# A change to a kernel

A Trainium2 kernel in Tile. Each change is traced through the code before it is run; then its result is given, and at the end why.

## The inputs

The reference program's inputs, by name, type and shape:

~~~text
x: float32 [625, 1024]
src: int32 [20000]
dst: int32 [20000]
edge_type_2: int32 [20000]
L0_gnn_ln_weight: float32 [1024]
L0_gnn_W_rel: float32 [2, 1024, 286]
L0_gnn_W_root: float32 [1024, 286]
L0_gnn_conv_bias: float32 [286]
L0_gnn_wo_weight: float32 [286, 1024]
L0_ffn_rW: float32 [1024, 8]
L0_ffn_rb: float32 [8]
L0_ffn_W1: float32 [8, 1024, 256]
L0_ffn_b1: float32 [8, 256]
L0_ffn_W2: float32 [8, 256, 1024]
L0_ffn_b2: float32 [8, 1024]
L0_ffn_sW1: float32 [2, 1024, 256]
L0_ffn_sb1: float32 [2, 256]
L0_ffn_sW2: float32 [2, 256, 1024]
L0_ffn_sb2: float32 [2, 1024]
~~~

## The kernel

This version passes the check below. Parts that the changes do not touch are left out, as marked.

~~~python
from contextlib import ExitStack
import concourse.bass as bass
import concourse.tile as tile
from concourse import mybir
from concourse._compat import with_exitstack
from concourse.masks import make_identity
F32 = mybir.dt.float32
F16 = mybir.dt.float16
BF16 = mybir.dt.bfloat16
I32 = mybir.dt.int32
I16 = mybir.dt.int16
AF = mybir.ActivationFunctionType
ALU = mybir.AluOpType
AX = mybir.AxisListType
N = 625
D = 1024
E = 20000
R = 2
F = 286
H = 256
NE = 8
NS = 2
TP = 125
NT = N // TP
# ... lines 25 to 41 stand in the diff
NM2 = NH2 + 1
NQ = NJ - NM2
YB = 1024
HS = 64
QS = 32
NM = 5
FK = 96
NFK = 3
HK = H // 128
LN_EPS = 1e-5
T5_EPS = 1e-6
@with_exitstack
def dense_kernel(
    ctx: ExitStack,
    tc: tile.TileContext,
    x: bass.AP,
    src: bass.AP,
    dst: bass.AP,
    edge_type: bass.AP,
    ln_w: bass.AP,
    W_rel: bass.AP,
    W_root: bass.AP,
    conv_bias: bass.AP,
    wo: bass.AP,
    rW: bass.AP,
# ... lines 67 to 76 left out
):
    nc = tc.nc
    const = ctx.enter_context(tc.tile_pool(name="const", bufs=1))
    big = ctx.enter_context(tc.tile_pool(name="big", bufs=1))
    small = ctx.enter_context(tc.tile_pool(name="small", bufs=3))
    rows = ctx.enter_context(tc.tile_pool(name="rows", bufs=3))
    wts = ctx.enter_context(tc.tile_pool(name="wts", bufs=2))
    psum = ctx.enter_context(tc.tile_pool(name="psum", bufs=1, space=bass.MemoryType.PSUM))
    def ps_acc(name):
        return psum.tile([128, 512], F32, tag="acc", name=name, bufs=5)
    def ps_mm(name):
        return psum.tile([128, 512], F32, tag="mm", name=name, bufs=3)
    def bcast_rows(v, parts):
        return bass.AP(tensor=v.tensor, offset=v.offset, ap=[[0, parts], [1, v.shape[0]]])
    src_i = const.tile([EP, EC], I32, name="src_i")
    dst_i = const.tile([EP, EC], I32, name="dst_i")
    ety_i = const.tile([EP, EC], I32, name="ety_i")
    nc.sync.dma_start(src_i, src.rearrange("(p c) -> p c", p=EP))
    nc.scalar.dma_start(dst_i, dst.rearrange("(p c) -> p c", p=EP))
    nc.sync.dma_start(ety_i, edge_type.rearrange("(p c) -> p c", p=EP))
# ... lines 97 to 113 left out
    gnn = ExitStack()
    gbig = gnn.enter_context(tc.tile_pool(name="gbig", bufs=1))
    oneh = gnn.enter_context(tc.tile_pool(name="oneh", bufs=5))
    grow = gnn.enter_context(tc.tile_pool(name="grow", bufs=2))
    wg = gbig.tile([128, KD, R + 1, F], F32, name="wg")
    for r in range(R):
        nc.scalar.dma_start(wg[:, :, r, :], W_rel[r].rearrange("(k p) f -> p k f", p=128))
    nc.scalar.dma_start(wg[:, :, R, :], W_root.rearrange("(k p) f -> p k f", p=128))
# ... lines 122 to 133 left out
    KEYS = R * N
    iota = const.tile([128, KEYS], F16, name="iota")
    nc.gpsimd.iota(iota, pattern=[[1, KEYS]], base=0, channel_multiplier=0,
                   allow_small_or_imprecise_dtypes=True)
# ... lines 138 to 140 left out
    nc.gpsimd.iota(lower, pattern=[[1, NE], [-1, NE]], base=0, channel_multiplier=0,
                   allow_small_or_imprecise_dtypes=True)
    nc.vector.tensor_scalar(lower, lower, 0.0, None, op0=ALU.is_gt)
    srcf = const.tile([EP, EC], F32, name="srcf")
    nc.vector.tensor_copy(srcf, src_i)
    key = const.tile([EP, EC], F32, name="key")
    nc.vector.scalar_tensor_tensor(key, ety_i, float(N), dst_i, op0=ALU.mult, op1=ALU.add)
    def rsqrt(v, scale, eps, name):
        c = small.tile([TP, 4], F32, tag="rsq", name=name)
        nc.vector.tensor_scalar(c[:, 0:1], v, scale, eps, op0=ALU.mult, op1=ALU.add)
        nc.scalar.activation(c[:, 1:2], c[:, 0:1], AF.Sqrt)
        nc.vector.reciprocal(c[:, 2:3], c[:, 1:2])
        nc.vector.scalar_tensor_tensor(c[:, 3:4], c[:, 2:3], c[:, 0:1], c[:, 2:3],
                                       op0=ALU.mult, op1=ALU.mult)
        nc.vector.tensor_scalar(c[:, 3:4], c[:, 3:4], -0.5, 1.5, op0=ALU.mult, op1=ALU.add)
# ... lines 156 to 158 left out
    def layernorm(row, h, name):
        st = small.tile([TP, 2, 6], F32, tag="st", name=name + "s")
        for s in range(2):
            nc.vector.bn_stats(st[:, s, :], row[:, s * 512 : (s + 1) * 512])
# ... lines 163 to 165 left out
        nc.vector.tensor_scalar(h, row, mv[:, 0:1], rstd, op0=ALU.subtract, op1=ALU.mult)
# ... lines 167 to 172 left out
    def norms(t):
        h = rows.tile([TP, D], F32, tag="h", name=f"h_{t}")
        layernorm(xh[:, t, :], h, f"ln1_{t}")
        hn = grow.tile([TP, D], F32, tag="hn", name=f"hn_{t}", bufs=1)
# ... lines 177 to 179 left out
        nc.scalar.activation(hn, h, AF.Copy, scale=r2)
        nc.vector.tensor_add(xh[:, t, :], xh[:, t, :], h)
        hns[t] = hn
    nT = big.tile([128, KD, N], F32, tag="actT", name="nT")
    def to_columns(t, row, colT, scaled):
        for g in range(2):
            p = ps_mm(f"p_t{g}_{t}")
            pv = p[:, : 4 * TP].rearrange("p (k n) -> p k n", k=4)
            for k in range(4):
                at = (4 * g + k) * 128
                nc.tensor.transpose(pv[:, k, :], row[:, at : at + 128], ident[:TP, :TP])
            o = colT[:, 4 * g : 4 * g + 4, t * TP : (t + 1) * TP]
            if scaled:
                w = vT[:, 4 * g : 4 * g + 4][:, :, None].to_broadcast([128, 4, TP])
                nc.vector.tensor_mul(o, pv, w)
            else:
                nc.scalar.copy(o, pv)
    CT = gbig.tile([128, NM, KEYS], F32, name="CT")
    PASSES = [(0, 418), (418, 418), (836, KEYS - 836)]
    def count_pass(i, between):
        c0, cn = PASSES[i]
        accs = [ps_acc(f"cnt_{i}_{m}") for m in range(NM)]
        for c in range(EC):
            oh_s = oneh.tile([EP, NM * 128], F16, tag="oh_s", name=f"ohs_{i}_{c}")
            nc.vector.tensor_scalar(oh_s, iota[:EP, : NM * 128], srcf[:, c : c + 1], None,
                                    op0=ALU.is_equal)
            oh_k = oneh.tile([EP, 418], F16, tag="oh_k", name=f"ohk_{i}_{c}")
            nc.vector.tensor_scalar(oh_k[:, :cn], iota[:EP, c0 : c0 + cn], key[:, c : c + 1], None,
                                    op0=ALU.is_equal)
            for m in range(NM):
                nc.tensor.matmul(accs[m][:, :cn], oh_s[:, m * 128 : (m + 1) * 128], oh_k[:, :cn],
                                 start=(c == 0), stop=(c == EC - 1))
            between(c)
        for m in range(NM):
            if m % 2:
                nc.vector.tensor_copy(CT[:, m, c0 : c0 + cn], accs[m][:, :cn])
            else:
                nc.scalar.copy(CT[:, m, c0 : c0 + cn], accs[m][:, :cn])
    P = gbig.tile([128, NM, R, F + 1], F32, name="P")
    nc.gpsimd.memset(P[:, :, :, F : F + 1], 1.0)
    agg = gbig.tile([TP, NT, F], F32, name="agg")
    rows_of = [min(128, N - 128 * m) for m in range(NM)]
    def project():
        for m in range(NM):
            n = rows_of[m]
            for r in range(R):
# ... lines 226 to 229 left out
                nc.scalar.copy(P[:n, m, r, :F], p[:n, :F])
        for d in range(NT):
            p = ps_mm(f"p_root_{d}")
            for k in range(KD):
                nc.tensor.matmul(p[:TP, :F], nT[:, k, d * TP : (d + 1) * TP], wg[:, k, R, :],
                                 start=(k == 0), stop=(k == KD - 1))
            nc.vector.tensor_add(agg[:, d, :], p[:TP, :F], cb)
    def aggregate(d, r):
        p = ps_mm(f"p_agg_{d}_{r}")
        at = r * N + d * TP
        for m in range(NM):
            n = rows_of[m]
            nc.tensor.matmul(p[:TP, : F + 1], CT[:n, m, at : at + TP], P[:n, m, r, :],
# ... lines 243 to 246 left out
        nc.vector.scalar_tensor_tensor(agg[:, d, :], p[:TP, :F], inv[:, 1:2], agg[:, d, :],
                                       op0=ALU.mult, op1=ALU.add)
    els = {}
    def elu(d):
        z = agg[:, d, :]
        lo = grow.tile([TP, F], F32, tag="lo", name=f"lo_{d}")
        nc.vector.tensor_scalar(lo, z, 0.0, None, op0=ALU.min)
        nc.scalar.activation(lo, lo, AF.Exp)
        el = grow.tile([TP, NFK * FK], F32, tag="el", name=f"el_{d}", bufs=3)
        nc.vector.memset(el[:, F:], 0.0)
        nc.vector.tensor_scalar(el[:, :F], z, 0.0, None, op0=ALU.max)
        nc.vector.scalar_tensor_tensor(el[:, :F], lo, -1.0, el[:, :F], op0=ALU.add, op1=ALU.add)
        els[d] = el
    h2s = {}
    def output_proj(d):
# ... lines 262 to 266 left out
        nc.scalar.copy(eT, pv)
        for s in range(2):
            cols = slice(s * 512, (s + 1) * 512)
            p = ps_acc(f"p_y_{d}_{s}")
# ... lines 271 to 278 left out
    def between0(c):
        t, at = divmod(c, EC // NT)
# ... lines 281 to 292 left out
    h2T = big.tile([128, KD, N], F32, tag="actT", name="h2T")
# ... lines 294 to 308 left out
    gnn.close()
    hid = ctx.enter_context(tc.tile_pool(name="hid", bufs=2))
# ... lines 311 to 313 left out
    wT = const.tile([NS + NE, N], F32, name="wT")
    def route():
        full = [TP, NT, NE, NE]
        other = gates[:, :, None, :].to_broadcast(full)
        own = gates[:, :, :, None].to_broadcast(full)
# ... lines 319 to 322 left out
        nc.vector.tensor_mul(equal, equal, lower[:, None, :, :].to_broadcast(full))
# ... lines 324 to 331 left out
        nc.vector.tensor_sub(ex, gates, top[:, :, None].to_broadcast(wide))
# ... lines 333 to 339 left out
        nc.vector.tensor_mul(w[:, :, NS:], ex, inv[:, :, None].to_broadcast(wide))
    def output_biases():
# ... lines 342 to 347 left out
        for d in range(NT):
            for s in range(2):
                cols = slice(s * 512, (s + 1) * 512)
                p = ps_acc(f"p_b2_{d}_{s}")
# ... lines 352 to 355 left out
    CUTS = ((0, 313), (313, N))
    def expert_in(i):
        w1, _ = loaded[i]
        hT = hid.tile([128, HK, N], F32, tag="hT", name=f"hT_{i}")
# ... lines 360 to 368 left out
    def expert_out(i, store):
        _, w2 = loaded[i]
        for d in range(NT):
            for s in range(2):
                cols = slice(s * 512, (s + 1) * 512)
                p = ps_acc(f"p_o_{i}_{d}_{s}")
# ... lines 375 to 377 left out
                nc.vector.scalar_tensor_tensor(xh[:, d, cols], p[:TP, :], w[:, d, i : i + 1],
                                               xh[:, d, cols], op0=ALU.mult, op1=ALU.add)
# ... lines 380 to 392 left out
def sparse_kernel(
    ctx: ExitStack,
    tc: tile.TileContext,
    flag,
    x: bass.AP,
    src: bass.AP,
    dst: bass.AP,
    edge_type: bass.AP,
    ln_w: bass.AP,
    W_rel: bass.AP,
    W_root: bass.AP,
    conv_bias: bass.AP,
    wo: bass.AP,
    rW: bass.AP,
    rb: bass.AP,
    W1: bass.AP,
    b1: bass.AP,
    W2: bass.AP,
    b2: bass.AP,
    sW1: bass.AP,
    sb1: bass.AP,
    sW2: bass.AP,
    sb2: bass.AP,
    out: bass.AP,
):
    nc = tc.nc
    def pool(stack, name, bufs=1, side="left", **kw):
        return stack.enter_context(tc.tile_pool(name=name, bufs=bufs, side=side,
# ... lines 421 to 435 stand in the diff
    gbig = pool(gnn, "gbig")
    gsum = pool(gnn, "gsum")
    rows = pool(gnn, "rows", NT)
    grow = pool(gnn, "grow", 2)
    cnts = ExitStack()
    cbig = pool(cnts, "cbig")
    crow = pool(cnts, "crow", 2)
    front = ExitStack()
    fbig = pool(front, "fbig", side="right")
    oneh = pool(front, "oneh", 8, side="right")
    PARTS = (slice(0, 112), slice(112, TP))
    EH = EC // 2
    rows_i = {}
    for name, v, eng in (("ety", edge_type, nc.sync), ("dst", dst, nc.scalar), ("src", src, nc.sync)):
        ti = fbig.tile([EH, 2 * EP], I32, name=f"{name}_i")
        eng.dma_start(ti, v.rearrange("(c p) -> c p", p=2 * EP))
        rows_i[name] = ti
    NV = KD + (NS + NE) * HK
    vec = fbig.tile([NV, 128], F32, name="vec")
    lnw = fbig.tile([KD, 128], F32, name="lnw")
    nc.scalar.dma_start(lnw, ln_w.rearrange("(k p) -> k p", p=128))
    xh = gsum.tile([128, NT, D], F32, name="xh")
    wg = fbig.tile([128, KD, R + 1, F], F32, name="wg")
    def load_x(t, n):
        nc.sync.dma_start(xh[:, t : t + n, :], bass.AP(tensor=x.tensor, offset=x.offset + t * TP * D,
                                                       ap=[[D, 128], [TP * D, n], [1, D]]))
    def load_w(r, w):
        nc.sync.dma_start(wg[:, :, r, :], w.rearrange("(k p) f -> p k f", p=128))
    load_x(0, 1)
    load_w(R, W_root)
    load_x(1, 1)
    load_x(2, 2)
    for r in PARTS:
        nc.sync.dma_start(xh[r, NT - 1, :], x[(NT - 1) * TP + r.start : (NT - 1) * TP + r.stop, :])
    for r in range(R):
# ... lines 471 to 483 stand in the diff
        nc.gpsimd.memset(sixteenth[:, t : t + 1], 16.0 ** -t)
    mask = const.tile([TP, NT], I32, name="mask")
    for m in range(NT):
        nc.gpsimd.memset(mask[:, m : m + 1], 15 << 4 * m)
    lower = const.tile([TP, NE, NE], F32, name="lower")
    nc.gpsimd.iota(lower, pattern=[[1, NE], [-1, NE]], base=0, channel_multiplier=0,
                   allow_small_or_imprecise_dtypes=True)
    below = const.tile([TP, TP], F16, name="below")
    nc.gpsimd.iota(below, pattern=[[1, TP]], base=0, channel_multiplier=-1,
                   allow_small_or_imprecise_dtypes=True)
    it = const.tile([TP, 128], F16, name="it")
    nc.gpsimd.iota(it, pattern=[[1, 128]], base=0, channel_multiplier=0,
                   allow_small_or_imprecise_dtypes=True)
    tid = const.tile([TP, 2, NT], F16, name="tid")
    nc.gpsimd.iota(tid, pattern=[[YB, 2], [TP, NT]], base=1, channel_multiplier=1,
                   allow_small_or_imprecise_dtypes=True)
    nt = 2 * NH2 + NQ
    kt = const.tile([1, 3, nt], F32, name="kt")
    nc.gpsimd.memset(kt, 4096.0)
    for half in range(2):
        for i, (step, base) in enumerate(((1, NQ), (2, half), (2, 0))):
            nc.gpsimd.iota(kt[:, i, half * NH2 : (half + 1) * NH2], pattern=[[step, NH2]], base=base,
                           channel_multiplier=0, allow_small_or_imprecise_dtypes=True)
    nc.gpsimd.iota(kt[:, 0, 2 * NH2 :], pattern=[[1, NQ]], base=0, channel_multiplier=0,
                   allow_small_or_imprecise_dtypes=True)
    kq = const.tile([1, 4], F32, name="kq")
    nc.gpsimd.iota(kq, pattern=[[1, 4]], base=0, channel_multiplier=0, allow_small_or_imprecise_dtypes=True)
    nc.vector.memset(onec, 1.0)
    epsc = {}
    for i, eps in enumerate((LN_EPS, T5_EPS)):
# ... lines 514 to 530 left out
        nc.gpsimd.tensor_add(join, join, ident[:, QC * i : QC * (i + 1)])
    bd = dram.tile([3, NS + NE, D], F32, name="bd")
    nc.gpsimd.dma_start(bd[:, :NS, :], bass.AP(tensor=sb2.tensor, offset=sb2.offset,
                                               ap=[[0, 3], [D, NS], [1, D]]))
    nc.gpsimd.dma_start(bd[:, NS:, :], bass.AP(tensor=b2.tensor, offset=b2.offset,
                                               ap=[[0, 3], [D, NE], [1, D]]))
    b23 = const.tile([3 * QC, D], BF16, name="b23")
    def bias_parts():
        b2x = io.tile([3 * QC, D], F32, tag="io", name="b2x")
        nc.vector.memset(b2x, 0.0)
        for j in range(3):
            nc.gpsimd.dma_start(b2x[j * QC : j * QC + 3 * (NS + NE)], bd.rearrange("i e d -> (i e) d"))
        b2h = rt.tile([3 * QC, D], BF16, name="b2h")
        for j in range(3):
            with tc.issue_after(named.ins):
                nc.vector.tensor_copy(b2h, b2x)
            nc.scalar.copy(b23[j * QC : (j + 1) * QC], b2h[j * QC : (j + 1) * QC])
            if j < 2:
                nc.vector.tensor_sub(b2x, b2x, b2h)
    rw_t = const.tile([128, KD, QC], F32, name="rw_t")
    nc.vector.memset(rw_t[:, :, NE:], 0.0)
    nc.gpsimd.dma_start(rw_t[:, :, :NE], rW.rearrange("(k p) e -> p k e", p=128))
    wo_t = gbig.tile([128, 2, D], F32, name="wo_t")
    FL = F - 256
    nc.sync.dma_start(wo_t, wo[:256].rearrange("(t p) m -> p t m", p=128))
# ... lines 556 to 568 stand in the diff
            for j in range(2):
                nc.tensor.transpose(pv[:, a, j, :], rowf[:, a, j * EP : (j + 1) * EP], ident[:EH, :EH])
        wide = [EP, EH, 2, 2]
        def column(v):
            return v.rearrange("p (c j) b -> p c j b", j=2)
        def pairs(v):
            return v.rearrange("p j c -> p c j")[:, :, :, None].to_broadcast(wide)
        with tc.issue_after(table.ins):
            nc.scalar.copy(column(cols[:, KW_]), pairs(pv[:, 1]))
        q = fbig.tile([EP, 3, 2, EH], F32, name="q")
        nc.vector.tensor_scalar(q[:, 0], pv[:, 0], -float(TP // 2), 1.0 / TP, op0=ALU.add, op1=ALU.mult)
        nc.vector.tensor_scalar(q[:, 1], q[:, 0], ROUND, -ROUND, op0=ALU.add, op1=ALU.add)
        nc.vector.scalar_tensor_tensor(q[:, 2], q[:, 1], -float(TP), pv[:, 0], op0=ALU.mult, op1=ALU.add)
        nc.scalar.copy(column(cols[:, SP_]), pairs(q[:, 2]))
        return nc.vector.tensor_scalar(column(cols[:, VV_].bitcast(I16)), pairs(q[:, 1]), 4096.0, 7168.0,
                                       op0=ALU.mult, op1=ALU.add)
    flagf = const.tile([1, 2], F32, name="flagf")
    deg = const.tile([TP, R * NT], F32, name="deg")
    def check():
        p = ps_mm("p_deg")
        nc.tensor.matmul(p[:1, : R * NT], onec[:TP], deg, start=True, stop=True)
        nc.vector.tensor_reduce(flagf[:, 0:1], p[:1, : R * NT], axis=AX.X, op=ALU.add)
        nc.vector.tensor_scalar(flagf[:, 0:1], flagf[:, 0:1], float(E), None, op0=ALU.not_equal)
    def rsqrt(v, eps, name, n=1):
        c = small.tile([TP, 4, NT], F32, tag="rsq", name=name)
        c = [c[:, i, :n] for i in range(4)]
        with ExitStack() as order:
            if n == 2:
                order.enter_context(tc.issue_after(second[1].ins))
            nc.scalar.activation(c[3], v, AF.Sqrt, bias=epsc[eps])
        nc.vector.reciprocal(c[0], c[3])
        nc.vector.scalar_tensor_tensor(c[1], v, eps, c[0], op0=ALU.add, op1=ALU.mult)
        nc.vector.scalar_tensor_tensor(c[2], c[1], -0.5, c[0], op0=ALU.mult, op1=ALU.mult)
        r = small.tile([TP, NT], F32, tag="rsqo", name=name + "o")[:, :n]
        nc.vector.scalar_tensor_tensor(r, c[2], 1.5, c[0], op0=ALU.add, op1=ALU.mult)
        return r
    def layernorm(row, h, name):
        st = small.tile([TP, 2, 6], F32, tag="st", name=name + "s")
        for s in range(2):
            nc.vector.bn_stats(st[:, s, :], row[:, s * 512 : (s + 1) * 512])
# ... lines 609 to 611 left out
        nc.vector.tensor_scalar(h, row, mv[:, 0:1], rstd, op0=ALU.subtract, op1=ALU.mult)
    vT = const.tile([128, NV], F32, name="vT")
    lT = const.tile([128, KD], F32, name="lT")
    def transpose_lnw():
        p = ps_mm("p_lnw")
        nc.tensor.transpose(p[:, :KD], lnw, ident[:KD, :KD])
        nc.scalar.copy(lT, p[:, :KD])
# ... lines 619 to 626 left out
    def stats(t):
# ... lines 628 to 633 left out
        last = nc.vector.tensor_scalar(neg, mv[:, t, 0:1], -1.0, None, op0=ALU.mult)
        h = rows.tile([TP, D], F32, tag="h", name=f"h_{t}")
        with ExitStack() as order:
            if t == 1:
                order.enter_context(tc.issue_after(evicted[0].ins))
            moved = nc.scalar.activation(h, xh[:TP, t, :], AF.Identity, bias=neg)
        if t == 1:
            second.extend((last, moved))
        hs[t] = h
        return last
# ... lines 644 to 648 left out
        nc.vector.tensor_mul(ms[:, :n], var, rstd[:, a:b])
        nc.vector.tensor_mul(ms[:, :n], ms[:, :n], rstd[:, a:b])
        r = rsqrt(ms[:, :n], T5_EPS, f"t5_{a}", n)
        nc.vector.tensor_mul(sc2[:, 0, a:b], r, rstd[:, a:b])
        nc.vector.tensor_mul(sc2[:, 1, a:b], sc2[:, 0, a:b], sixteenth[:, a:b])
    def add_h(t):
        nc.vector.scalar_tensor_tensor(xh[:TP, t, :], hs[t], rstd[:, t : t + 1], xh[:TP, t, :],
                                       op0=ALU.mult, op1=ALU.add)
    evicted, second = [], []
    nT = fbig.tile([128, KD, N], F32, name="nT")
    def to_columns(t, row, colT, scaled):
        for g in range(2):
            p = ps_mm(f"p_t{g}_{t}")
            pv = p[:, : 4 * TP].rearrange("p (k n) -> p k n", k=4)
            for k in range(4):
                at = (4 * g + k) * 128
                nc.tensor.transpose(pv[:, k, :], row[:, at : at + 128], ident[:TP, :TP])
            o = colT[:, 4 * g : 4 * g + 4, t * TP : (t + 1) * TP]
            if scaled and g:
                v = nc.vector.tensor_mul(o, pv, lT[:, 4:8][:, :, None].to_broadcast([128, 4, TP]))
            elif scaled:
                for k in range(4):
                    a = nc.scalar.activation(o[:, k, :], pv[:, k, :], AF.Copy, scale=lT[:, k : k + 1])
            else:
# ... lines 673 to 704 stand in the diff
                return v.rearrange("p g (a b) -> p g a b", b=2)
# ... lines 706 to 735 stand in the diff
        nc.gpsimd.memset(P[:, m, :, 0, F:], 16.0 ** -m)
    agg = gbig.tile([TP, NT, F], F32, name="agg")
    def project(i):
        r, m = divmod(i, NT)
        r = (r - 1) % (R + 1)
        p = ps_acc(f"p_pr_{m}_{r}")
        for k in range(KD):
            nc.tensor.matmul(p[:TP, :F], nT[:, k, m * TP : (m + 1) * TP], wg[:, k, r, :],
                             start=(k == 0), stop=(k == KD - 1))
        if r < R:
            rest = crow.tile([TP, F], F32, tag="rest", name=f"rest_{m}_{r}")
            nc.scalar.activation(rest, p[:TP, :F], AF.Copy, scale=sc2[:, 1, m : m + 1])
            parts = [P[:, m, r, i, :F] for i in range(3)]
            for i in range(2):
                nc.scalar.copy(parts[i], rest)
                nc.vector.tensor_sub(parts[2] if i else rest, rest, parts[i])
        else:
            nc.vector.scalar_tensor_tensor(agg[:, m, :], p[:TP, :F], sc2[:, 0, m : m + 1], cb,
# ... lines 754 to 760 stand in the diff
                                 start=(m == 0 and i == 0), stop=(m == NT - 1 and i == 2))
        nc.scalar.copy(deg[:, R * d + r : R * d + r + 1], p[:TP, F : F + 1])
        inv = small.tile([TP, 2], F32, tag="inv", name=f"inv_{d}_{r}")
        nc.vector.tensor_scalar(inv[:, 0:1], p[:TP, F : F + 1], 1.0, None, op0=ALU.max)
        nc.vector.reciprocal(inv[:, 1:2], inv[:, 0:1])
        nc.vector.scalar_tensor_tensor(agg[:, d, :], p[:TP, :F], inv[:, 1:2], agg[:, d, :],
                                       op0=ALU.mult, op1=ALU.add)
    els = {}
    def elu(d):
        z = agg[:, d, :]
        lo = grow.tile([TP, F], F32, tag="lo", name=f"lo_{d}")
        nc.vector.tensor_scalar(lo, z, 0.0, None, op0=ALU.min)
        nc.scalar.activation(lo, lo, AF.Exp)
        el = grow.tile([TP, 256 + 2 * QC], F32, tag="el", name=f"el_{d}", bufs=2)
        nc.vector.memset(el[:, 256:], 0.0)
        nc.vector.tensor_scalar(el[:, :F], z, 0.0, None, op0=ALU.max)
        nc.vector.scalar_tensor_tensor(el[:, :F], lo, -1.0, el[:, :F], op0=ALU.add, op1=ALU.add)
        nc.scalar.copy(el[:, 256 + QC : F + QC], el[:, 256:F])
        els[d] = el
    eTs = {}
    def elu_columns(d):
        p = ps_mm(f"p_elT_{d}")
        pv = p[:, : 3 * TP].rearrange("p (k n) -> p k n", k=3)
        eT = grow.tile([128, 3, TP], F32, tag="eT", name=f"eT_{d}", bufs=NT)
        for k in range(3):
            n = min(128, 256 + 2 * QC - k * 128)
            nc.tensor.transpose(pv[:n, k, :], els[d][:, k * 128 : k * 128 + n], ident[:TP, :TP])
        nc.scalar.copy(eT[:, :2], pv[:, :2])
        nc.scalar.copy(eT[: 2 * QC, 2], pv[: 2 * QC, 2])
        eTs[d] = eT
    h2s = {}
    def output_proj(d):
        eT = eTs[d]
        ps = [ps_acc(f"p_y_{d}_{s}") for s in range(2)]
# ... lines 795 to 811 left out
    def warm(n):
        for _ in range(n):
            nc.tensor.matmul(scrap[:, :128], iota, iota, start=True, stop=True)
    scrap = ps_acc("scrap")
    warm(24)
    behind = edge_columns()
    transpose_lnw()
    warm(40)
    ahead = stats(0)
    after = {c: [] for c in range(EC)}
    def at(c, f, *args):
        after[c].append((f, args))
    for t, (c0, c1) in enumerate(((0, 3), (4, 9), (13, 19), (16, 22), (20, 26))):
        if t:
            at(c0, stats, t)
        at(c1, to_columns, t, None, nT, True)
    zero = fbig.tile([128, D], F32, name="zero")
    def clear():
        nc.gpsimd.memset(zero, 0.0)
        for a in range(2):
            to = bass.AP(tensor=yt.tensor, offset=yt.offset + (a * YB + 1) * D, ap=[[D, 128], [128 * D, NT], [1, D]])
            nc.sync.dma_start(to, zero[:, None, :].to_broadcast([128, NT, D]))
    at(50, clear)
    at(30, transpose_vec)
    at(6, scales, 0, 2)
    at(18, scales, 2, 4)
    at(21, scales, 4, NT)
    for i, c in enumerate((7, 15, 21, 24, 28, *range(34, 72, 8), *range(74, 114, 9))):
        at(c, project, i)
    for t in range(NT):
        at(40 + 16 * t, add_h, t)
    for d, cs in enumerate(((70, 117), (78, 121), (106, 128), (138, 146))):
        for r in range(R):
            at(cs[r], aggregate, d, r)
        at(cs[1], elu, d)
        at(cs[1] + 8, elu_columns, d)
    def between(c):
        for f, args in after[c]:
            if f is to_columns:
                args = (args[0], hs[args[0]], *args[2:])
# ... lines 852 to 857 stand in the diff
        for e in es:
            nc.sync.dma_start(w1a[:, e], W1[e].rearrange("(k p) h -> p k h", p=128))
    load_w1(range(2))
    sh_in = ExitStack()
    for s in range(NT + 2):
        if s == 0:
            for r in range(R):
                aggregate(NT - 1, r)
            elu(NT - 1)
            check()
            cnts.close()
            rt = pool(sh_in, "rt", side="right")
            shi = pool(sh_in, "shi", side="right")
            sw1 = shi.tile([128, NS, KD, H], F32, name="sw1")
            for i in range(NS):
                nc.sync.dma_start(sw1[:, i], sW1[i].rearrange("(k p) h -> p k h", p=128))
            load_w1(range(2, NE))
            h2T = shi.tile([128, KD, N], F32, name="h2T")
        if s < NT:
            output_proj(s)
        if s == 0:
            elu_columns(NT - 1)
        if 0 <= s - 2 < NT:
            to_columns(s - 2, h2s[s - 2], h2T, False)
    gnn.close()
    hid = pool(ctx, "hid")
    io = pool(ctx, "io", 3)
    w2a = pool(ctx, "w2a").tile([128, NE, HK, D], F32, name="w2a")
    for e in range(NE):
        nc.sync.dma_start(w2a[:, e], W2[e].rearrange("(k p) d -> p k d", p=128))
    CUTS = ((0, 313), (313, N))
    gT = rt.tile([128, 2, TP], F32, name="gT")
    gates = const.tile([TP, NT, NE], F32, name="gates")
    def gate():
        p = ps_mm("p_gate")
        last = NT - 1
        for at in range(2):
            for k in range(KD // (3 * at + 1)):
                for i in range(4):
                    c, t = (2 * i + k, last) if at else (k, i)
                    nc.tensor.matmul(p[QC * i : QC * (i + 1), at * TP : (at + 1) * TP], rw_t[:, c, :],
                                     h2T[:, c, t * TP : (t + 1) * TP], start=(k == 0),
                                     stop=(k == KD // (3 * at + 1) - 1))
            nc.vector.tensor_scalar(gT[:, at, :], p[:, at * TP : (at + 1) * TP], rb_t[:, at : at + 1], None,
                                    op0=ALU.add)
        p = ps_mm("p_gr")
        nc.tensor.transpose(p[:TP, :128], gT[:, 0, :], ident)
        nc.tensor.matmul(p[:TP, 128 : 128 + QC], gT[:, 1, :], join, start=True, stop=True)
        pv = p[:TP, : NT * QC].rearrange("p (t e) -> p t e", t=NT)
        nc.vector.tensor_copy(gates, pv[:, :, :NE])
    w = const.tile([TP, NT, NS + NE], F32, name="w")
    wT = hid.tile([3 * QC, N], BF16, name="wT")
    sel = const.tile([TP, NT, NE], F16, name="sel")
    wide = [TP, NT, NE]
    def route():
        full = [TP, NT, NE, NE]
        other = gates[:, :, None, :].to_broadcast(full)
        own = gates[:, :, :, None].to_broadcast(full)
# ... lines 916 to 920 left out
        nc.vector.tensor_mul(equal, equal, lower[:, None, :, :].to_broadcast(full))
        nc.vector.tensor_add(above, above, equal)
        cnt = const.tile(wide, F32, name="cnt")
        nc.vector.tensor_reduce(cnt, above, axis=AX.X, op=ALU.add)
        nc.vector.tensor_scalar(sel, cnt, 1.5, None, op0=ALU.is_lt)
# ... lines 926 to 928 left out
        nc.vector.tensor_sub(ex, gates, top[:, :, None].to_broadcast(wide))
# ... lines 930 to 936 left out
        nc.vector.tensor_mul(w[:, :, NS:], ex, inv[:, :, None].to_broadcast(wide))
    shT = hid.tile([128, NS, HK, N], F32, name="shT")
    def shared_in(i, t):
        b = KD + i * HK + t
        for a, z in CUTS:
            p = ps_acc(f"p_sh_{i}_{t}_{a}")
# ... lines 943 to 947 left out
    tok = const.tile([128, NJ], I32, name="tok")
    row = const.tile([128, NJ], I32, name="row")
    ej = const.tile([1, nt + 4], I32, name="ej")
    def slots():
        nc.vector.tensor_scalar(below, below, 0.0, None, op0=ALU.is_gt)
        ones = const.tile([TP, TP], F16, name="ones")
# ... lines 954 to 959 left out
        for t in range(NT - 1):
            nc.tensor.matmul(rank[:, t + 1 :, :], ones,
                             sel[:, t][:, None, :].to_broadcast([TP, NT - 1 - t, NE]),
# ... lines 963 to 966 left out
        ti = const.tile([TP, 4, NE], I32, name="ti")
        nc.vector.tensor_scalar(ti[:, 3], q[:TP, :NE], float(QS - 1), None, op0=ALU.add)
# ... lines 969 to 974 left out
        for i, s in enumerate((1, 2, 4)):
# ... lines 976 to 979 left out
        sh = const.tile([TP, 2], I32, name="sh")
# ... lines 981 to 984 left out
        nc.vector.tensor_scalar(taken[:, 1:2], taken[:, 0:1], -128.0, float(NJ * 128), op0=ALU.mult, op1=ALU.add)
        own = const.tile([TP, 5, NE], F32, name="own")
        nc.vector.tensor_scalar(own[:, 0], whole, 128.0, None, op0=ALU.mult)
        nc.vector.scalar_tensor_tensor(own[:, 1], half, float(HS), own[:, 0], op0=ALU.mult, op1=ALU.add)
        nc.vector.scalar_tensor_tensor(own[:, 2], base_q, float(QS), own[:, 1], op0=ALU.mult, op1=ALU.subtract)
        nc.vector.tensor_scalar(own[:, 2], own[:, 2], float(NH2 * 128), None, op0=ALU.add)
        nc.vector.scalar_tensor_tensor(own[:, 3], base_h, float(HS), own[:, 0], op0=ALU.mult, op1=ALU.subtract)
        nc.vector.tensor_scalar(own[:, 4], base_w, 128.0, float(NM2 * 128), op0=ALU.mult, op1=ALU.add)
# ... lines 993 to 995 left out
        nc.vector.tensor_tensor(pos, rank, own[:, 2][:, None, :].to_broadcast(wide), op=ALU.add)
        for i in range(2):
            inside = const.tile(wide, F32, name=f"inside_{i}")
            nc.vector.tensor_tensor(inside, rank, own[:, 1 - i][:, None, :].to_broadcast(wide), op=ALU.is_lt)
            nc.vector.tensor_mul(inside, inside, own[:, 3 + i][:, None, :].to_broadcast(wide))
            nc.vector.tensor_add(pos, pos, inside)
        gone = const.tile(wide, F32, name="gone")
        nc.vector.scalar_tensor_tensor(gone, pos, float(NJ * 128), taken[:, 1:2, None].to_broadcast(wide),
                                       op0=ALU.is_ge, op1=ALU.mult)
        nc.vector.tensor_sub(pos, pos, gone)
        m = const.tile([TP, 2, NT, NE], F32, name="m")
        nc.vector.scalar_tensor_tensor(m[:, 0], pos, -4096.0, sel, op0=ALU.add, op1=ALU.mult)
# ... lines 1008 to 1012 left out
        nc.vector.tensor_tensor(m, m, ab[:, :, :, None].to_broadcast(both_), op=ALU.is_equal)
        nc.vector.tensor_mul(m, m, w[:, None, :, NS:].to_broadcast(both_))
        nc.vector.tensor_reduce(wab, m, axis=AX.X, op=ALU.add)
        nc.vector.tensor_scalar(ab[:, 0], ab[:, 0], 4096.0, None, op0=ALU.add)
        full = const.tile([TP, 2, NT], I32, name="full")
        nc.vector.tensor_copy(full, ab)
        col = const.tile([TP, 2, NT], I32, name="col")
# ... lines 1020 to 1028 left out
        nc.vector.tensor_scalar(tid, tid, over[:, 4:5], None, op0=ALU.mult)
        pc = const.tile([TP, 2, 2, NT], F16, name="pc")
        nc.vector.tensor_copy(pc[:, 0], full)
        nc.vector.tensor_copy(pc[:, 1], col)
        oh = rt.tile([TP, 2, NT, 128], F16, name="oh")
        oj = const.tile([TP, 2, NT, NJ], F16, name="oj")
        q = ps_mm("p_tok")
        for a in range(2):
            nc.vector.tensor_tensor(oh[:, a], it[:, None, :].to_broadcast([TP, NT, 128]),
                                    pc[:, 0, a][:, :, None].to_broadcast([TP, NT, 128]), op=ALU.is_equal)
            nc.vector.tensor_tensor(oj[:, a], it[:, None, :NJ].to_broadcast([TP, NT, NJ]),
                                    pc[:, 1, a][:, :, None].to_broadcast([TP, NT, NJ]), op=ALU.is_equal)
            nc.vector.tensor_mul(oj[:, a], oj[:, a], tid[:, a, :, None].to_broadcast([TP, NT, NJ]))
# ... lines 1042 to 1047 left out
        nc.vector.tensor_scalar(t[:, 0], q[:, :NJ], float(YB), float(YB), op0=ALU.is_ge, op1=ALU.mult)
        nc.vector.scalar_tensor_tensor(t[:, 1], q[:, :NJ], -1.0, t[:, 0], op0=ALU.add, op1=ALU.subtract)
        named = nc.vector.tensor_scalar(tok, t[:, 1], 0.0, float(N - 1), op0=ALU.max, op1=ALU.min)
        nc.vector.tensor_scalar(t[:, 0], q[:, :NJ], 0.5, 4.0 * YB, op0=ALU.is_lt, op1=ALU.mult)
        nc.vector.tensor_tensor(row, t[:, 0], q[:, :NJ], op=ALU.add)
        for at in (0, NH2):
            k = kt[:, 0, at : at + NH2]
            nc.vector.tensor_tensor(k, k, taken[:1, 0:1].to_broadcast([1, NH2]), op=ALU.subtract)
        ge = const.tile([1, 2, nt, NE], F32, name="ge")
        es = const.tile([1, 2 * nt], F32, name="es")
        for i, end in enumerate((end_w, end_h)):
            nc.vector.tensor_tensor(ge[:, i], end[:1, None, :].to_broadcast([1, nt, NE]),
                                    kt[:, i][:, :, None].to_broadcast([1, nt, NE]), op=ALU.is_le)
        nc.vector.tensor_reduce(es.rearrange("o (a n) -> o a n", a=2), ge, axis=AX.X, op=ALU.add)
        nc.vector.tensor_tensor(kt[:, 2], kt[:, 2], end_h[:1, NE - 1 :].to_broadcast([1, nt]), op=ALU.is_lt)
# ... lines 1063 to 1066 left out
        nc.vector.tensor_tensor(gq, end_q[:1, None, :].to_broadcast([1, 4, NE]),
                                kq[:, :, None].to_broadcast([1, 4, NE]), op=ALU.is_le)
        nc.vector.tensor_reduce(es[:, nt : nt + 4], gq, axis=AX.X, op=ALU.add)
        nc.vector.tensor_scalar(ej, es[:, : nt + 4], float(NE - 1), None, op0=ALU.min)
# ... lines 1071 to 1073 left out
    def weights_T():
        nc.vector.tensor_scalar(w[:, :, NS:], w[:, :, NS:], float(NS), None, op0=ALU.mult)
# ... lines 1076 to 1099 left out
    sh_in.close()
    mid = pool(ctx, "mid")
    hjT = mid.tile([128, NJ, HK, 128], F32, name="hjT")
    xts = ExitStack()
    xt = pool(xts, "xt", 2, side="right")
    _, e_of = nc.values_load_multi_w_load_instructions(
        ej, engines=[mybir.EngineType.PE, mybir.EngineType.Activation], min_val=0, max_val=NE - 1,
        skip_runtime_bounds_check_because="a count of eight ends at most, cut to seven")
# ... lines 1108 to 1114 left out
    def fetch(j):
# ... lines 1116 to 1120 left out
        for g in range(2):
            p = ps_acc(f"p_x{g}_{j}")
# ... lines 1123 to 1129 left out
            else:
                copied = nc.scalar.copy(o, pv)
        xsT[j] = t_
        for jj, a, e in copies.get(j, ()):
            w1m[jj, a] = xt.tile([128, 1, KD, H], F32, tag="w1m", bufs=3, name=f"w1m_{jj}_{a}")
            with tc.issue_after(copied.ins):
                for k in range(0, KD, 2):
                    nc.scalar.copy(w1m[jj, a][:, :, k : k + 2], w1a[:, bass.ds(e, 1), k : k + 2])
# ... lines 1138 to 1168 left out
    xts.close()
    in_w.close()
    late = pool(ctx, "late", side="right")
# ... lines 1172 to 1177 left out
    gat = pool(ctx, "gat", 15, side="right")
    ORDER = (*whole[:3], *range(NM2), *whole[3:])
    w2m = {}
    for j in ORDER:
        for a, _, e in parts(j)[1:]:
            for k in range(HK):
                w2m[j, a, k] = gat.tile([128, D], F32, tag="y", name=f"w2m_{j}_{a}_{k}")
                nc.scalar.copy(w2m[j, a, k][:, None, :], w2a[:, bass.ds(e, 1), k, :])
    sent = []
    for n, j in enumerate(ORDER):
        y = gat.tile([128, D], F32, tag="y", name=f"ys_{j}")
        for s in range(2):
            at = slice(s * 512, (s + 1) * 512)
            p = ps_acc(f"p_yj_{j}_{s}")
# ... lines 1192 to 1198 left out
            else:
                nc.scalar.copy(y[:, at], p)
        sent.append(nc.gpsimd.indirect_dma_start(
            out=yt, out_offset=bass.IndirectOffsetOnAxis(ap=row[:, j : j + 1], axis=0), in_=y, in_offset=None,
# ... lines 1203 to 1213 left out
    def add(*args):
        with ExitStack() as order:
            if added:
                order.enter_context(tc.issue_after(added[-1].ins))
            added.append(nc.vector.scalar_tensor_tensor(*args, op0=ALU.mult, op1=ALU.add))
# ... lines 1219 to 1225 left out
    for d in range(NT):
# ... lines 1227 to 1230 left out
        for at in ((0, 512), (512, D)) if d < NT - 1 else ((0, 512), (512, 768), (768, D)):
            n = at[1] - at[0]
            at = slice(*at)
            p = (ps_mm if banks % 8 > 4 else ps_acc)(f"p_o_{d}_{at.start}")
# ... lines 1235 to 1248 left out
def gnn_ffn_kernel(tc, *args):
    nc = tc.nc
    with tc.tile_pool(name="flags", bufs=1) as flags:
        flag = flags.tile([1, 1], I32, name="flag")
        sparse_kernel(tc, flag, *args)
        off = nc.values_load(flag, min_val=0, max_val=EC * 4 + 1)
        with tc.If(off > 0):
            dense_kernel(tc, *args)
_INS = [
    "x", "src", "dst", "edge_type_2", "L0_gnn_ln_weight", "L0_gnn_W_rel", "L0_gnn_W_root",
# ... lines 1259 to 1261 left out
_OUTS = [((N, D), "float32")]
def kernel(**inputs):
# ... lines 1264 to 1270 left out
    for name in _INS:
        a = _np.ascontiguousarray(inputs[name])
        arrays[f"in_{name}_dram"] = a
        args.append(nc.dram_tensor(f"in_{name}_dram", a.shape, _mybir.dt.from_np(a.dtype), kind="ExternalInput").ap())
    for i, (shape, dtype) in enumerate(_OUTS):
        dt = _mybir.dt.from_np(_np.dtype(dtype))
        args.append(nc.dram_tensor(f"out_{i}_dram", shape, dt, kind="ExternalOutput").ap())
# ... lines 1278 to 1281 left out
~~~

## The check

Each version is built for the chip and then run in the instruction-level simulator with its race detector on. The run must end, and the outputs must be finite and agree with the reference within bounds. A version can fail by a data race, a semaphore race, a deadlock, NaN or inf, wrong values, a read of memory that it has not written, or a refusal by the build. The simulator fills memory that was never written with NaN and refuses most reads of bytes that still belong to an earlier tile. Tile gives a tile its slot at its first write; tiles of one tag take their slots in the order in which the code first writes them, while other ready work may be reordered; a deadlock over slots is found when the kernel is built.

## Change 1, to the kernel above

~~~diff
--- before.py
+++ after.py
@@ -25,17 +25,17 @@
 KD = D // 128
 EP = 125
 EC = E // EP
-WD = 64
-NW = 10
-ND = NW * WD
+WD = 63
+DB = 2
 SH = 313
 PACK = 4096
 ROUND = 1.5 * 2.0**23
+DEG = E // N
 SLACK = 384
-BAND = [
-    (max(0, (EP * c - SLACK) >> 11), min(NW - 1, (EP * c + EP - 1 + SLACK) >> 11))
-    for c in range(EC)
-]
+LOW = [max(0, (EP * c - SLACK) // DEG) for c in range(EC)]
+SPAN = (EP - 1 + 2 * SLACK) // DEG + 2
+GROUPS = (4,) * 4 + (8,) * 18
+assert sum(GROUPS) == EC and LOW[-1] + SPAN >= N
 QC = 32
 NJ = 11
 NH2 = 3
@@ -421,15 +421,16 @@
                                                 reuse_waits="tile", **kw))
     const = pool(ctx, "const")
     small = pool(ctx, "small", 3)
-    psum = ctx.enter_context(tc.tile_pool(name="psum", bufs=1, space=bass.MemoryType.PSUM))
+    banks_of = ExitStack()
+    psum, nacc = [banks_of.enter_context(tc.tile_pool(name="psum", bufs=1, space=bass.MemoryType.PSUM))], [3]
     dram = ctx.enter_context(tc.tile_pool(name="dram", bufs=1, space=bass.MemoryType.DRAM))
     h2d = dram.tile([N, D], F32, name="h2d")
     x1d = dram.tile([N, D], F32, name="x1d")
     yt = dram.tile([2 * YB, D], F32, name="yt")
     def ps_acc(name):
-        return psum.tile([128, 512], F32, tag="acc", name=name, bufs=5)
+        return psum[0].tile([128, 512], F32, tag="acc", name=name, bufs=nacc[0])
     def ps_mm(name):
-        return psum.tile([128, 512], F32, tag="mm", name=name, bufs=3)
+        return psum[0].tile([128, 512], F32, tag="mm", name=name, bufs=3)
     def bcast_rows(v, parts):
         return bass.AP(tensor=v.tensor, offset=v.offset, ap=[[0, parts], [1, v.shape[0]]])
     gnn = ExitStack()
@@ -471,13 +472,10 @@
         load_w(r, W_rel[r])
     ident = const.tile([128, 128], F32, name="ident")
     make_identity(nc, ident)
-    KEYS = R * ND
     iota = fbig.tile([128, 128], F16, name="iota")
     nc.gpsimd.iota(iota, pattern=[[1, 128]], base=0, channel_multiplier=0,
                    allow_small_or_imprecise_dtypes=True)
-    iotk = fbig.tile([128, KEYS], F16, name="iotk")
-    nc.gpsimd.iota(iotk, pattern=[[WD, NW], [ND, R], [1, WD]], base=0, channel_multiplier=0,
-                   allow_small_or_imprecise_dtypes=True)
+    KR = 2 * SPAN
     onec = const.tile([128, 1], F32, name="onec")
     sixteenth = const.tile([TP, NT], F32, name="sixteenth")
     for t in range(NT):
@@ -556,13 +554,23 @@
     wo_r = gbig.tile([2 * QC, 512], F32, name="wo_r")
     for s in range(2):
         nc.sync.dma_start(wo_r[s * QC : s * QC + FL], wo[256:, s * 512 : (s + 1) * 512])
+    low = fbig.tile([EH, 2, 2], F32, name="low")
+    nc.gpsimd.iota(low[:, 0], pattern=[[EP, 2]], base=-SLACK, channel_multiplier=2 * EP,
+                   allow_small_or_imprecise_dtypes=True)
+    nc.vector.tensor_scalar(low[:, 1], low[:, 0], 1.0 / DEG, 0.5 / DEG - 0.5, op0=ALU.mult, op1=ALU.add)
+    nc.vector.tensor_scalar(low[:, 1], low[:, 1], ROUND, -ROUND, op0=ALU.add, op1=ALU.add)
+    nc.vector.tensor_scalar(low[:, 1], low[:, 1], 0.0, 2.0, op0=ALU.max, op1=ALU.mult)
     SP_, KW_, VV_ = range(3)
     cols = fbig.tile([EP, 3, EC, 2], F16, name="cols")
     def edge_columns():
         rowf = fbig.tile([EH, 2, 2 * EP], F32, name="rowf")
+        two = [EH, 2, EP]
+        nc.vector.tensor_tensor(rowf[:, 0].rearrange("c (j p) -> c j p", j=2),
+                                rows_i["ety"].rearrange("c (j p) -> c j p", j=2),
+                                low[:, 1][:, :, None].to_broadcast(two), op=ALU.subtract)
+        nc.vector.scalar_tensor_tensor(rowf[:, 1], rows_i["dst"], float(R), rowf[:, 0],
+                                       op0=ALU.mult, op1=ALU.add)
         nc.vector.tensor_copy(rowf[:, 0], rows_i["src"])
-        nc.vector.scalar_tensor_tensor(rowf[:, 1], rows_i["ety"], float(ND), rows_i["dst"],
-                                       op0=ALU.mult, op1=ALU.add)
         p = ps_mm("p_edge")
         pv = p[:EP, : 2 * EC].rearrange("p (a j c) -> p a j c", a=2, j=2)
         for a in (0, 1):
@@ -673,32 +681,26 @@
                 nc.scalar.copy(o, pv)
         if scaled and t == 0:
             evicted.extend((a, v))
-    CT = cbig.tile([TP, NT, KEYS], BF16, name="CT")
-    def count_out(w, acc):
-        xi = crow.tile([TP, R * WD], I32, tag="xi", name=f"xi_{w}")
-        nc.scalar.activation(xi, acc[:TP, : R * WD], AF.Copy, scale=256.0)
-        five = [TP, NT, R * WD]
-        ct = crow.tile(five, I32, tag="ct", name=f"ct_{w}")
+    CT = cbig.tile([TP, NT, R * N], BF16, name="CT")
+    def count_out(d, n, acc):
+        xi = crow.tile([TP, R * WD], I32, tag="xi", name=f"xi_{d}")[:, : R * n]
+        nc.scalar.activation(xi, acc[:, : R * n], AF.Copy, scale=256.0)
+        five = [TP, NT, R * n]
+        ct = crow.tile([TP, NT, R * WD], I32, tag="ct", name=f"ct_{d}")[:, :, : R * n]
         nc.vector.tensor_tensor(ct, xi[:, None, :].to_broadcast(five),
                                 mask[:, :, None].to_broadcast(five), op=ALU.bitwise_and)
         for r in range(R):
-            o = CT[:, :, r * ND + w * WD : r * ND + (w + 1) * WD]
-            nc.scalar.copy(o, ct[:, :, r * WD : (r + 1) * WD])
-    GROUP = 4
-    groups = []
-    for c in range(EC):
-        if groups and len(groups[-1]) < GROUP and BAND[groups[-1][0]] == BAND[c]:
-            groups[-1].append(c)
-        else:
-            groups.append([c])
+            nc.scalar.copy(CT[:, :, r * N + d : r * N + d + n], ct.rearrange("p t (d r) -> p t d r", r=R)[:, :, :, r])
+    nil = fbig.tile([1, 512], BF16, name="nil")
+    nc.gpsimd.memset(nil, 0.0)
+    MAXG = max(GROUPS)
+    ends = [R * TP * min(DB * (b + 1), NT) for b in range((NT + DB - 1) // DB)]
     def count_windows(between):
-        accs = {}
-        for cs in groups:
-            c0, g = cs[0], len(cs)
-            lo, hi = BAND[c0]
-            kn = (hi - lo + 1) * 128
-            oh_s = oneh.tile([EP, GROUP, 128], F16, tag="oh_s", name=f"ohs_{c0}")
-            oh_k = oneh.tile([EP, GROUP, 256], F16, tag="oh_k", name=f"ohk_{c0}")
+        accs = []
+        c0 = 0
+        for g in GROUPS:
+            oh_s = oneh.tile([EP, MAXG, 128], F16, tag="oh_s", name=f"ohs_{c0}")
+            oh_k = oneh.tile([EP, MAXG, KR], F16, tag="oh_k", name=f"ohk_{c0}")
             def both(what, n):
                 return [EP, g, n // 2, 2], cols[:, what, c0 : c0 + g][:, :, None, :].to_broadcast([EP, g, n // 2, 2])
             def halves(v):
@@ -706,30 +708,38 @@
             order = ExitStack()
             if c0 == 0:
                 order.enter_context(tc.issue_after(ahead.ins))
-            elif c0 == 2 * GROUP:
+            elif c0 == 8:
                 order.enter_context(tc.issue_after(second[0].ins))
+            row = iota[:EP].rearrange("p (a b) -> p a b", b=2)
             shape, key = both(SP_, 128)
-            row = iota[:EP].rearrange("p (a b) -> p a b", b=2)
             os = halves(oh_s[:, :g, :])
             nc.vector.tensor_tensor(os, row[:, None].to_broadcast(shape), key, op=ALU.is_equal)
             nc.vector.tensor_tensor(os, os, both(VV_, 128)[1], op=ALU.mult)
-            shape, key = both(KW_, kn)
-            row = iotk[:EP, lo * 128 : lo * 128 + kn].rearrange("p (a b) -> p a b", b=2)
-            nc.vector.tensor_tensor(halves(oh_k[:, :g, :kn]), row[:, None].to_broadcast(shape), key,
+            shape, key = both(KW_, KR)
+            nc.vector.tensor_tensor(halves(oh_k[:, :g, :]), row[:, None, :SPAN].to_broadcast(shape), key,
                                     op=ALU.is_equal)
             order.close()
-            for i, c in enumerate(cs):
-                for w in range(lo, hi + 1):
-                    first = c == 0 or BAND[c - 1][1] < w
-                    last = c == EC - 1 or BAND[c + 1][0] > w
+            for i in range(g):
+                c = c0 + i
+                a, z = R * LOW[c], R * min(LOW[c] + SPAN, N)
+                for b, end in enumerate(ends):
+                    base = ends[b - 1] if b else 0
+                    f, t = max(a, base), min(z, end)
+                    if f >= t:
+                        continue
+                    first = b == len(accs)
                     if first:
-                        accs[w] = ps_acc(f"cnt_{w}")
-                    nc.tensor.matmul(accs[w][:, : R * WD], oh_s[:, i, :],
-                                     oh_k[:, i, (w - lo) * 128 : (w - lo + 1) * 128],
-                                     start=first, stop=last)
+                        accs.append(psum[0].tile([128, 512], F32, tag="cnt", name=f"cnt_{b}", bufs=2))
+                        nc.tensor.matmul(accs[b], nil[:, :128], nil, start=True, stop=False)
+                    last = c == EC - 1 or R * LOW[c + 1] >= end
+                    nc.tensor.matmul(accs[b][:, f - base : t - base], oh_s[:, i, :], oh_k[:, i, f - a : t - a],
+                                     start=False, stop=last)
                     if last:
-                        count_out(w, accs.pop(w))
+                        for d in range(DB * b, min(DB * (b + 1), NT)):
+                            for h in range(0, TP, WD):
+                                count_out(d * TP + h, min(WD, TP - h), accs[b][:TP, R * (d * TP + h) - base :])
                 between(c)
+            c0 += g
     P = cbig.tile([TP, NT, R, 3, F + 1], BF16, name="P")
     nc.gpsimd.memset(P[:, :, :, :, F:], 0.0)
     for m in range(NT):
@@ -754,7 +764,7 @@
                                            op0=ALU.mult, op1=ALU.add)
     def aggregate(d, r):
         p = ps_mm(f"p_agg_{d}_{r}")
-        at = r * ND + d * TP
+        at = r * N + d * TP
         for m in range(NT):
             for i in range(3):
                 nc.tensor.matmul(p[:TP, : F + 1], CT[:, m, at : at + TP], P[:, m, r, i],
@@ -852,6 +862,9 @@
             f(*args)
     count_windows(between)
     front.close()
+    banks_of.close()
+    psum[0] = ctx.enter_context(tc.tile_pool(name="psum2", bufs=1, space=bass.MemoryType.PSUM))
+    nacc[0] = 5
     in_w = ExitStack()
     w1a = pool(in_w, "w1a", side="right").tile([128, NE, KD, H], F32, name="w1a")
     def load_w1(es):
~~~

### Trace

1. Hunks in order.
   - Constants: `WD` 64 to 63; `DB`, `DEG`, `LOW`, `SPAN` and `GROUPS` replace `NW`, `ND` and `BAND`.
   - PSUM: pool in its own stack `banks_of`; `acc` drops from 5 to 3 until the close.
   - `iotk` and `KEYS` go; `KR` enters.
   - `low` (fbig) is new; `edge_columns` forms keys relative to a chunk's low end.
   - `CT` becomes [TP, NT, R*N]; `count_out` takes (d, n, acc).
   - `nil` (fbig) is new; `count_windows` uses tag `cnt`, bufs 2, three banks in turn.
   - `aggregate` indexes with `r * N`.
   - After `front.close()`, `psum2` opens with `acc` at 5.

2. Constants. N=625, E=20000, EP=125, so EC=160 and DEG=32. SPAN = (124+768)//32 + 2 = 29 and KR = 58. LOW[0]=0, LOW[159]=(19875-384)//32=609, and 609+29=638 covers 625. GROUPS sums to 16+144=160, so the assert holds. Is the span wide enough for the slack? The extent is 892/32=27.875, so the floors differ by at most 28, which 29 columns hold.

3. `low`. Iota gives 250p+125j-384, which is 125c-384 with c=2p+j. The next line makes (v+0.5)/32-0.5, which lies within 0.49 of floor(v/32), so adding and subtracting `ROUND` yields that floor. `op0=ALU.max, op1=ALU.mult` then gives 2*max(0, floor), matching `R*LOW[c]`. GpSimd writes `low[:, 0]` before VectorE reads it, both in SBUF, which the engines allow.

4. `rowf`. `rowf[:, 0]` first holds ety-2*LOW, then `rowf[:, 1]` becomes 2*dst+that, and only then does `tensor_copy(rowf[:, 0], rows_i["src"])` overwrite it. All three precede the transposes. Are the keys exact in F16? They stay under 2048 in size. An edge outside the span matches no column and lowers the degree sum, which `check` compares with E.

5. PSUM budget. The first pool holds acc 3 + mm 3 + cnt 2 = 8 banks; `psum2` holds 5+3 = 8. The Trainium skill's PSUM page gives 8 banks per partition. `scrap` takes an `acc` slot and its printed writes end with `warm(40)`, before the close. Every printed user reaches the pool through `psum[0]`, so later calls take the new one.

6. SBUF. `oneh` per buffer goes from 1024+2048 to 2048+928 bytes; `CT` from 12800 to 12500; `iotk` (2560) goes, while `nil` (1024) and `low` (16) arrive. There is no growth to sum.

7. One-hots. `row[:, None, :SPAN]` gives 29 pairs, 58 columns, equal to `KR // 2` pairs from `both(KW_, KR)`. For g=4 only `:g` is written and only i<4 read. At c0=8 `second[0]` is needed; `stats(1)` is queued at c=4, so it exists.

8. Bank arithmetic. `ends` = [500, 1000, 1250], bases 0, 500, 1000, each at most 500 columns of the 512.
   - c=0: a=0, z=58, b=0: `first`, the `nil` matmul with `start=True` covers the entire bank over 128 partitions, writes zeros and sets the bits; the counts then add with `start=False`. This is the accumulation rule of the skill's PSUM page used as intended.
   - Is `nil` written? `nc.gpsimd.memset(nil, 0.0)` comes before.
   - c=67: LOW[67]=(8375-384)//32=249, LOW[68]=(8500-384)//32=253, so 506>=500 and bank 0 is `last` here.
   - c=159 closes bank 2. Bank 2 starts after bank 0 is evicted, so two `cnt` slots suffice.

9. `count_out`. For each d, h is 0 (n=63) and 63 (n=62). `xi` and `ct` are cut to 2n, and the `(d r)` split picks stride 2 into `CT[..., r*N+d : r*N+d+n]`. All 625 columns of each relation are covered once every bank closes, and `aggregate` uses the same `r * N` layout.

10. When are those columns written relative to their readers? Eviction now happens per bank of two token blocks, not per window of 64. The readers are queued by unchanged printed lines: `enumerate(((70, 117), (78, 121), (106, 128), (138, 146)))` with `at(cs[r], aggregate, d, r)`, and `between(c)` runs `f(*args)` at once.
    - d=0 at 70 and 117, d=1 at 78 and 121: bank 0 evicts at c=67, in time.
    - d=2 and d=3 share bank 1, end 1000. LOW[131]=(16375-384)//32=15991//32=499, so 998<1000 at c=130. LOW[132]=(16500-384)//32=16116//32=503, so 1006>=1000. Bank 1 is therefore `last` only at c=131.
    - `aggregate(2, 0)` is traced at c=106, with at=0*625+250=250, and reads `CT[:, m, 250:375]`. By then only bank 0 has been copied out: columns 0..249 and 625..874 of `CT`.

11. Does any other line write columns 250..374 before c=106? `CT` has no memset in the printed lines; its only writer is `count_out`, called only inside `if last:`. The block's calls `count_out(250, 63, ...)` and `count_out(313, 62, ...)` come at c=131. Tile orders conflicting accesses by program order, so the later write is made to wait for the earlier read; it cannot supply the read. `aggregate(2, 1)` at c=128 reads 875..999, also unwritten, and `elu(2)` follows at 128.

12. Was the old schedule safe at these points? Block 2 needed windows 3 to 5. Window 5 closed when (125(c+1)-384)>>11 exceeded 5, at c=101, before 106. Window 7 for block 3 closed at c=134, before 138. The table of times fitted the windows that were removed; nothing moved it to the new banks. Block 3 at 138 and 146 still falls after c=131, and block 4 runs after the loop.

13. Remaining places. The `psum2` switch follows `count_windows`, when all `cnt` and `mm` tiles have had their readers traced. `R * (d*TP+h) - base` for d=4 is 0 and 126 in bank 2, within the bank.

14. Weighing. The fault is in trace order, so it holds on every schedule: `aggregate(2, 0)` multiplies columns of `CT` that no instruction has written. The bytes hold the simulator's NaN fill or an earlier tile's data. NaN in `agg` for block 2 would follow from the same read, so it ranks behind as its consequence. No race is implied, because the late write is ordered after the read. The forecast is a failure by reading memory never written, with NaN the nearest alternative label.

Verdict before the run: it reads memory that it has not written, or goes out of bounds (chance of passing: 4 in 100).

### Result

The version read memory that it had not written, or went out of bounds.

~~~text
RuntimeError: Attempt to read data for sbuf tensor CT_204 (id: 45) accessed memory that's uninitialized
~~~

## Trying a fix

Steps 10 and 11 found it: the uninitialized `CT_204` is `CT`, whose columns 250 to 374 and 875 to 999 are read at c=106 and c=128, while bank 1 closes at c=131. The repair here moves both block-2 reads beyond that eviction.

~~~diff
--- before.py
+++ after.py
@@ -851,5 +851,5 @@
     for t in range(NT):
         at(40 + 16 * t, add_h, t)
-    for d, cs in enumerate(((70, 117), (78, 121), (106, 128), (138, 146))):
+    for d, cs in enumerate(((70, 117), (78, 121), (132, 136), (138, 146))):
         for r in range(R):
             at(cs[r], aggregate, d, r)
~~~

At c=132 and c=136 both halves of block 2 in `CT` are written. Blocks 0 and 1 follow c=67, and block 3 follows c=131. `elu(2)` lands at 136 and `elu_columns(2)` at 144, before `elu(3)` at 146, so the two `el` slots keep their order; no space is added. The remaining risk is a second fault in the new PSUM pools or counts that the early stop hid. Chance of passing: 86 in 100.

The patched version passed the check.

The run confirms that moving both block-2 reads behind bank 1's eviction cures the fault. It shows no second fault in the one-hots, the banks or the pool switch, on the check's inputs; the patched version was not run on a chip. Block 2's two reads are now traced after chunks 132 and 136 instead of after chunks 106 and 128. The bank layout is kept whole, and no other entry of the table needs mending.

## Why change 1 failed

The deciding rule comes from how Tile builds dependencies: conflicting accesses to a tile are ordered as the code traces them, so a reader traced before its producer gets no data from it. Before the change, the closing times of the 64-wide windows protected these lines; block 2's last window was copied out at c=101.

On a chip the read would take stale SBUF bytes as counts, so the sparse result is harmed. The same counts feed `deg`, so `check` may divert the run to `dense_kernel`; part of the flag's path is left out, and this is not run.

The trace in hindsight. Step 10 decided it by setting the closing time of bank 1 against the table of times. Step 11 closed the other way out by finding no other printed writer, and step 12 recounts correctly when the old windows closed. The result settles that the read is refused as uninitialized, ahead of the NaN that step 14 ranked behind it.

To carry over. When accumulation is regrouped so that results are copied out at other iterations, recompute the iteration at which each block is written and compare it with every hard-coded time at which a reader is traced.
